# A change to a kernel

A Trainium2 kernel in raw Bass. Each change is traced through the code before it is run; then its result is given, and at the end why.

## The inputs

From the reference program:

~~~python
kernel_name = 'mk_gnn_resnorm_d2_gnn_r8_28f723'
~~~

The reference program's inputs, by name, type and shape:

~~~text
x: float32 [6250, 128]
src: int32 [100000]
dst: int32 [100000]
edge_weight: float32 [100000]
L0_gnn_W1: float32 [128, 128]
L0_gnn_b1: float32 [128]
L0_gnn_W2: float32 [256, 128]
L0_gnn_b2: float32 [128]
L0_gnn_W3: float32 [128, 128]
L0_gnn_b3: float32 [128]
L1_gnn_W: float32 [128, 128]
L1_gnn_b: float32 [128]
~~~

## The kernel

This version passes the check below. Parts that the changes do not touch are left out, as marked.

~~~python
import concourse.bass as bass
from concourse import mybir
from contextlib import ExitStack
P = 128
D = 128
N = 6250
E = 100000
H = -(-N // P)
NP = P * H
HX = -(-H // 4) * 4
GT = 4
GE = GT * P
TA = 2 * GT
PA = 98
T = PA * TA
EP = T * P
G = T // GT
# ... lines 18 to 25 stand in the diff
LASTE = E - (PA - 1) * EPA
CH = 7
CN = CH * P
NORM = [8, 8, 8, 8, 8, 6, 3]
NC = len(NORM)
XL = 16
NBK = H
SL = 3
CK = 2
FR = P
K = T // CK
GK = GT // CK
# ... lines 38 to 40 left out
NF = K
NPAIR = NF + NBK - 1
PU = 20
PL = 10
# ... lines 45 to 55 stand in the diff
THIRD = 1.0 / 3.0
NB = -(-H // GT)
LO = 64
# ... lines 59 to 66 stand in the diff
F32 = mybir.dt.float32
I32 = mybir.dt.int32
U8 = mybir.dt.uint8
BF = mybir.dt.bfloat16
def gnn_kernel(nc, x, src, dst, edge_weight, W1, b1, W2, b2, W3, b3, WL, bL, out):
    ds = bass.ds
    IOA = bass.IndirectOffsetOnAxis
    with ExitStack() as ctx:
        def sb(name, shape, dt=F32):
            return ctx.enter_context(nc.sbuf_tensor(name, shape, dt))
        def psum(name, shape):
            return ctx.enter_context(nc.psum_tensor(name, shape, F32))
        def sem(name):
            return ctx.enter_context(nc.semaphore(name))
        def dram(name, shape, dt=F32):
            return nc.dram_tensor(name, shape, dt, kind="Internal").ap()
        q_tab = dram("q_tab", [NP, D])
        seg_tab = dram("seg_tab", [EP, D])
        p_tab = dram("p_tab", [HX * P, D])
# ... lines 86 to 88 left out
        seg_row_tab = dram("seg_row_tab", [G, 2, GE], U8)
# ... lines 90 to 92 left out
        after = sb("after", [P, P])
# ... lines 94 to 98 left out
        iota_p = sb("iota_p", [P, 1])
        iota_f = sb("iota_f", [P, P])
        node_id = sb("node_id", [P, H])
        diff = sb("diff", [P, P])
# ... lines 103 to 111 stand in the diff
        is_last = sb("is_last", [P, 1])
# ... lines 113 to 130 left out
        qg = whole[:, 3 * HX * D:3 * HX * D + RING * GE].rearrange("p (r t d) -> p r t d", t=GT, d=D)
# ... lines 132 to 146 left out
        blk_t = sb("blk_t", [P, T])
        src_ti = sb("src_ti", [P, T], I32)
        late = sb("late", [P, 2, T])
        w_t, slot_t = late[:, 0, :], late[:, 1, :]
# ... lines 151 to 167 left out
        part = sb("part", [P, max(NORM), 6])
        mv = sb("mv", [P, H, 2])
        std = sb("std", [P, H])
# ... lines 171 to 185 stand in the diff
        begin = sb("begin", [NBK, 1])
# ... lines 187 to 193 left out
        slot_cols = slot_vals[:, :, :].rearrange("p k v -> p (k v)")
        run = sb("run", [P, 2, GE])
        run_e = sb("run_e", [P, UN, GT, D])
        l1 = lambda at, n: whole[:, at:at + n]
        loaded = l1(2 * GT * 132, PL * RW).rearrange("p (r w) -> p r w", w=RW)
        pick = l1(HX * D, 2 * CK * GK * SLOTS).rearrange("p (s j e) -> p s j e", s=2, j=CK)
        fat = l1(HX * D + 2 * GT * SLOTS, RR * RW).rearrange("p (r w) -> p r w", w=RW)
        node_hot = l1(HX * D, PS * SL * P).rearrange("p (r q n) -> p r q n", q=SL, n=P)
        later = junk[0:WIDE, :, :].rearrange("p t d -> p (t d)").bitcast(BF)[:, 0:2 * GK * FR].rearrange("p (s c j) -> p s c j", s=2, c=GK)
# ... lines 203 to 215 stand in the diff
        rel_rows = m1[:, :, :].rearrange("p a e -> p (a e)").bitcast(U8)
# ... lines 217 to 224 left out
        hot = [c for a in (win[:, :, :, :].rearrange("p a t d -> p (a t d)"), oh[:, :, :].rearrange("p a e -> p (a e)"),
# ... lines 226 to 228 left out
        m1_ps = psum("m1_ps", [P, 2, GE])
        z_ps = psum("z_ps", [P, 2, GE])
        t_ps = psum("t_ps", [P, 2, GE])
        s_ps = psum("s_ps", [P, 2, GE])
# ... lines 233 to 239 left out
        COUNT, MANY = GT * NBK, GT * NBK + GK * NBK
        firsts_bank, step_bank = s_ps[0:WIDE, 0, 0:K], s_ps[0:WIDE, 0, 0:K]
        begin_bank, passed_bank = s_ps[0:NBK, 1, 0:1], t_ps[:, 0, 0:NPAIR]
        fat_bank = [z_ps, t_ps]
# ... lines 244 to 250 stand in the diff
        pads_set = sem("pads_set")
        dst_ld, src_ld, w_ld, wt_ld = map(sem, ("dst_ld", "src_ld", "w_ld", "wt_ld"))
        x_ld = [sem(f"x_ld{k}") for k in range(-(-H // XL))]
        consts_a, consts = sem("consts_a"), sem("consts")
        dve_own, counted = sem("dve_own"), sem("counted")
# ... lines 256 to 259 left out
        src_ready, tr_out, tr_copied = sem("src_ready"), sem("tr_out"), sem("tr_copied")
# ... lines 261 to 264 left out
        tile_rows = [sem(f"tile_rows{k}") for k in range(len(edge_rows))]
# ... lines 266 to 276 stand in the diff
        turn_done, passed_ps, pairs_done, blocks_done = map(sem, ("turn_done", "passed_ps", "pairs_done", "blocks_done"))
        fat_zero = sem("fat_zero")
        q_ld = [sem(f"q_ld{s}") for s in range(RING)]
        oh_done, m1_done, relu1, z_done, relu2, run_done, t_done, run_ev = map(
            sem, ("oh_done", "m1_done", "relu1", "z_done", "relu2", "run_done", "t_done", "run_ev"))
# ... lines 282 to 286 left out
        rel_ready, perm_step, perm_ready, vals_ps, vals_in = map(sem, ("rel_ready", "perm_step", "perm_ready", "vals_ps", "vals_in"))
# ... lines 288 to 291 left out
        fat_st = [sem(f"fat_st{s}") for s in range(RR)]
# ... lines 293 to 295 left out
        def grp(i, r, n=UN):
# ... lines 297 to 311 stand in the diff
        node = lambda a: a.rearrange("(h p) d -> p h d", p=P)
        block = ctx.enter_context(nc.Block())
        @block.gpsimd
        def _(pool):
            nc.gpsimd.memset(ident[:], 0.0).then_inc(consts_a, 1)
            nc.gpsimd.memset(shift[:], 0.0).then_inc(consts_a, 1)
# ... lines 318 to 324 stand in the diff
            nc.gpsimd.iota(lasts[:, TA:TA + 1], pattern=[[0, 1]], base=0, channel_multiplier=TA, **kw).then_inc(consts, 1)
# ... lines 326 to 338 stand in the diff
                                    pattern=[[1, P]], channel_multiplier=-1).then_inc(consts, 1)
            nc.gpsimd.affine_select(out=shift[:], in_=shift[:], compare_op=ALU.not_equal, fill=1.0, base=-1,
                                    pattern=[[-1, P]], channel_multiplier=1).then_inc(consts, 1)
            nc.gpsimd.affine_select(out=corner[:], in_=corner[:], compare_op=ALU.not_equal, fill=1.0, base=1 - P,
                                    pattern=[[1, P]], channel_multiplier=P).then_inc(consts, 1)
            pool.wait_ge(consts, CONSTS - 1)
            nc.gpsimd.affine_select(out=diff[:], in_=ident[:], compare_op=ALU.not_equal, fill=-1.0, base=-1,
                                    pattern=[[1, P]], channel_multiplier=-1).then_inc(consts, 1)
# ... lines 347 to 350 left out
            for c in range(CH):
                k = c % len(edge_rows)
                pool.wait_ge(tile_found, c + 1)
                if c >= len(edge_rows):
                    pool.wait_ge(counted, c - len(edge_rows) + 1)
                for h in range(CH):
# ... lines 357 to 372 stand in the diff
            pool.wait_ge(fat_zero, 1)
            for k in range(K):
# ... lines 375 to 378 left out
                pool.indirect_dma_start(tab[:, :], IOA(ap=row_at[0:FR, k:k + 1], axis=0), fat[0:FR, k % RR, :], None).then_inc(fat_st[k % RR], 16)
        @block.sync
        def _(sp):
# ... lines 382 to 398 left out
            for a, sbuf in ((seg_row_tab[:, 0, :], rel_u8), (seg_row_tab[:, 1, :], cont_u8)):
                sp.dma_start(a.rearrange("(p q) e -> p q e", p=PA),
                             sbuf[:, :].rearrange("p (q e) -> p q e", e=GE)).then_inc(tabs_st, 16)
            sp.wait_ge(base_ld, 16)
            sp.dma_start(base_row[:, :], base_tab[:, :]).then_inc(base_ld, 16)
            for k in range(HX // GT):
                sp.wait_ge(pq_sb, 2 * k + 2)
# ... lines 406 to 414 stand in the diff
            bases = {}
            def windows(table, g):
                if g % 2 == 0:
                    _, bases[0] = nc.values_load_multi_w_load_instructions(
                        base_row[0:1, GT * g:GT * (g + 2)], engines=bass.OrderedEngineSet([mybir.EngineType.SP]), min_val=0, max_val=NP,
# ... lines 420 to 444 stand in the diff
                         rel_rows[:, 0:full_rows * P].rearrange("p (j e) -> p j e", e=P)).then_inc(rel_st, 16)
            sp.dma_start(rel_tab[full_rows * P:SL * K, :], rel_rows[0:SL * K - full_rows * P, full_rows * P:(full_rows + 1) * P]).then_inc(rel_st, 16)
# ... lines 447 to 486 left out
        def _(act):
# ... lines 488 to 543 left out
            def relu_2(i, r):
                s = r % 2
                act.wait_ge(z_done, grp(i, r) + 1)
                nc.scalar.activation(z_ps[:, s, :], z_ps[:, s, :], ACT.Relu, bias=bias[:, 2:3]).then_inc(relu2, 1)
            def run_copy(i, r):
                act.wait_ge(t_done, grp(i, r) + 1)
                if old(i, r - UN):
                    act.wait_ge(run_st[r % UN], 16 * i_of(i, r))
                nc.scalar.activation(run_e[:, r % UN, :, :], t_ps[:, r % 2, :].rearrange("p (t d) -> p t d", d=D), ACT.Copy).then_inc(run_ev, 1)
            def store(i, r):
# ... lines 554 to 573 stand in the diff
                nc.scalar.activation(std[:, cols], mv[:, cols, 1], ACT.Sqrt, bias=eps[:]).then_inc(std_done, 1)
# ... lines 575 to 632 left out
        def _(dve):
# ... lines 634 to 738 left out
            places(0, 0, SPLIT * CH, (SPLIT + 1) * CH)
            one_hots(range(SPLIT * CH))
            for c in range(SPLIT + 1, CH):
# ... lines 742 to 779 stand in the diff
                    dve.wait_ge(p_ps, HX // GT)
                    link(V.tensor_scalar(src_hi[:], src_ti[:, 0:T], 8, None, ALU.logical_shift_right))
                    V.tensor_scalar(vals[:, :, 0], rel_t[:], float(RELS), None, ALU.mult)
                if part == 1:
                    V.tensor_scalar(vals[:, :, 1], src_hi[:], 256.0, None, ALU.mult)
                    link(V.scalar_tensor_tensor(vals[:, :, 2], src_hi[:], -256.0, src_ti[:, 0:T], ALU.mult, ALU.add))
                if part == 2:
                    link(V.tensor_copy(w_hi, w_t[:]))
                    link(V.tensor_tensor(w_rest[:], w_t[:], w_hi, ALU.subtract))
# ... lines 789 to 828 stand in the diff
                if old(i, r - 2, RING):
                    dve.wait_ge(t_done, grp(i, r - 2, RING) + 1)
                first = 0.0
# ... lines 832 to 863 stand in the diff
# ... lines 864 to 866 left out
# ... lines 867 to 881 stand in the diff
                link(last)
                for h in range(NORM[c]):
                    last = V.bn_aggr(mv[:, norm_cols[c].start + h, :], part[:, h, :])
                last.then_inc(var_done, 1)
            def scales(n, c):
# ... lines 887 to 889 left out
# ... lines 890 to 896 stand in the diff
# ... lines 897 to 901 left out
            V.tensor_tensor_scan(total[:], lots[:], lots[:], 0.0, ALU.add, ALU.max).then_inc(sums_done, 1)
# ... lines 903 to 907 left out
            V.tensor_scalar(moved[:], moved[:], begin[:, :], None, ALU.add).then_inc(moved_done, 1)
            link(V.tensor_scalar(last_f[:], total[:, K - 1:K], begin[:, :], -1.0, ALU.add, ALU.add))
            link(V.tensor_scalar(last_i[:], last_f[:], 0.0, None, ALU.max))
            link(V.tensor_scalar(last_i[:], last_i[:], 7, None, ALU.logical_shift_right))
# ... lines 912 to 918 stand in the diff
            dve.wait_ge(rel_split, 1)
            V.scalar_tensor_tensor(slot_vals[:, :, 0], rel_f[:], -float(RELS), slot_vals[:, :, 0], ALU.mult, ALU.add).then_inc(rel_split, 1)
# ... lines 921 to 924 left out
            V.tensor_tensor(step_b[LO:WIDE, :], step_bank[LO:WIDE], step_hi[LO:WIDE], ALU.subtract).then_inc(step_done, 1)
# ... lines 926 to 1032 left out
        def _(pe):
# ... lines 1034 to 1118 left out
            for b in range(HX // GT):
                if b >= len(place_ps):
                    pe.wait_ge(p_ev, b - len(place_ps) + 1)
                for j in range(GT):
# ... lines 1123 to 1179 stand in the diff
            pe.wait_ge(tr_copied, 3)
            def second(i, r):
                s = r % 2
                pe.wait_ge(relu1, grp(i, r, RING) + 1)
                if old(i, r - 2, RING):
                    pe.wait_ge(run_done, grp(i, r - 2, RING) + 1)
                mm(z_ps[:, s, :], lhsT=w3[:], rhs=m1[:, s, :], start=True, stop=True).then_inc(z_done, 1)
            def by_edge(i, r):
                s = r % 2
                pe.wait_ge(run_done, grp(i, r, RING) + 1)
                if old(i, r - 2, RING):
                    pe.wait_ge(run_ev, grp(i, r - 2, RING) + 1)
                for j in range(GT):
# ... lines 1193 to 1209 stand in the diff
            mm(begin_bank, lhsT=after[0:NBK, 0:NBK], rhs=total[:, K - 1:K], start=True, stop=True).then_inc(begin_ps, 1)
            pe.wait_ge(moved_done, 1)
            mm(step_bank, lhsT=diff_w[:], rhs=moved[:], start=True, stop=True).then_inc(step_ps, 1)
            pe.wait_ge(turn_done, 1)
            pe.wait_ge(run_ev, G)
            mm(passed_bank, lhsT=ones[0:NBK, :], rhs=passed[:], start=True, stop=True).then_inc(passed_ps, 1)
# ... lines 1216 to 1295 left out
~~~

## The check

Each version is built for the chip and then run in the instruction-level simulator with its race detector on. The run must end, and the outputs must be finite and agree with the reference within bounds. A version can fail by a data race, a semaphore race, a deadlock, NaN or inf, wrong values, a read of memory that it has not written, or a refusal by the build. The simulator fills memory that was never written with NaN and refuses most reads of bytes that still belong to an earlier tile.

## Change 1, to the kernel above

~~~diff
--- before.py
+++ after.py
@@ -18,8 +18,8 @@
 UN = 4
 IT = G // UN
 RING = 3 * UN
-RB = 6
-LATE = 2
+RB = 3 * UN
+AHEAD = 3
 ITR = G // RING
 EPA = TA * P
 LASTN = N - (H - 1) * P
@@ -45,11 +45,9 @@
 PS = 5
 AHEAD = 4
 RR = 8
-SLOT_STEPS = 3
-SB = 4
-ST = SB * GT
+SLOT_STEPS = 5
+ST = 2 * GT
 NV = 6
-PERM_LAG = 6
 PERM_STEPS = 4
 RELS = 8192
 ROUND = 12582912.0
@@ -59,8 +57,8 @@
 WIDE = LO + NBK
 SPLIT = 4
 EPS = 1e-5
-WEIGHTS, CONSTS = 6, 14
-assert sum(NORM) == H and SPLIT * CH % GT == 0 and H == CH * CH and G % UN == 0 and NPAIR % PU == 0 and CK * P + (SL - 1) * NBK <= SL * FR and RR % (2 * GK) == 0 and G % SB == 0 and RING % SB == 0 and N < RELS and 0 < LASTE <= EPA and 0 < LASTN <= P
+WEIGHTS, CONSTS = 6, 13
+assert sum(NORM) == H and SPLIT * CH % GT == 0 and H == CH * CH and G % UN == 0 and NPAIR % PU == 0 and CK * P + (SL - 1) * NBK <= SL * FR and RR % (2 * GK) == 0 and G % 2 == 0 and RING % UN == 0 and UN % 2 == 0 and N < RELS and 0 < LASTE <= EPA and 0 < LASTN <= P
 ALU = mybir.AluOpType
 ACT = mybir.ActivationFunctionType
 AX_X = mybir.AxisListType.X
@@ -103,9 +101,8 @@
         scratch = sb("scratch", [P, NPAIR])
         after_b = sb("after_b", [P, P], BF)
         ones_b = sb("ones_b", [P, P], BF)
-        three_b = sb("three_b", [P, P], BF)
         unit_b = sb("unit_b", [P, GK * NBK], BF)
-        keep = sb("keep", [P, GK, NBK + 1])
+        keep = sb("keep", [P, 2 * GK, NBK + 1])
         after_w = sb("after_w", [NBK, WIDE])
         diff_w = sb("diff_w", [NBK, WIDE])
         step_b = sb("step_b", [WIDE, K], BF)
@@ -171,15 +168,15 @@
         rstd = sb("rstd", [P, H])
         shift_by = sb("shift_by", [P, H])
         eps = sb("eps", [P, 1])
-        row_bc = sb("row_bc", [P, RB, 2 * GE], U8)
+        row_bc = sb("row_bc", [P, UN, 2 * GE], U8)
         win = sb("win", [P, UN, GT, D])
         oh = sb("oh", [P, 2, GE])
         junk = sb("junk", [P, GT, P])
-        blk_oh = sb("blk_oh", [P, 2, GT, NBK], BF)
-        third = sb("third", [P, GK * NBK])
-        rows3 = sb("rows3", [P, GK, NBK + 1])
-        first_b = sb("first_b", [P, 2, GK, NBK + 1], BF)
-        _, picked = (scratch[:, k * GT * NBK:(k + 1) * GT * NBK].rearrange("p (t b) -> p t b", b=NBK) for k in range(2))
+        blk_oh = sb("blk_oh", [P, 4, GT, NBK], BF)
+        third = sb("third", [P, 2, GK * NBK])
+        rows3 = sb("rows3", [P, 2 * GK, NBK + 1])
+        first = sb("first", [P, 2 * GK, NBK + 1])
+        picked = scratch[:, 0:2 * GT * NBK].rearrange("p (t b) -> p t b", b=NBK)
         many = whole[0:NBK, 4 * HX * D:4 * HX * D + K]
         firsts, step_hi = (whole[0:WIDE, 4 * HX * D + k * K:4 * HX * D + (k + 1) * K] for k in (1, 2))
         lots, total, moved, passed = (whole[0:NBK, 3 * HX * D + k * NPAIR:3 * HX * D + k * NPAIR + (K, K, K, NPAIR)[k]] for k in range(4))
@@ -203,13 +200,15 @@
         row_at = sb("row_at", [P, K], I32)
         free0 = 2 * HX * D
         vals = l1(free0, T * NV // 2).bitcast(BF).rearrange("p (t v) -> p t v", v=NV)
-        row_hot = l1(free0 + T * NV // 2, ST * P // 2).bitcast(BF).rearrange("p (t r) -> p t r", r=P)
-        slot_hot = l1(free0 + T * NV // 2 + ST * P // 2, ST * SL * NV // 2).bitcast(BF).rearrange("p (t q v) -> p t q v", q=SL, v=NV)
-        free1 = free0 + T * NV // 2 + ST * P // 2 + ST * SL * NV // 2
+        row_hot = l1(free0 + T * NV // 2, ST * P).bitcast(BF).rearrange("p (s t r) -> p s t r", s=2, r=P)
+        slot_hot = l1(free0 + T * NV // 2 + ST * P, ST * SL * NV).bitcast(BF).rearrange("p (s t q v) -> p s t q v", s=2, q=SL, v=NV)
+        free1 = free0 + T * NV // 2 + ST * P + ST * SL * NV
         src_hi = l1(free1, T).bitcast(I32)
         w_rest = l1(free1 + T, T)
         slot_third, slot_row, slot_q = (l1(free1 + 2 * T + k * ST, ST) for k in range(3))
         q_hot = l1(free1 + 2 * T + 3 * ST, ST * SL).rearrange("p (t q) -> p t q", q=SL)
+        edge_oh = l1(HX * D, 4 * GE).rearrange("p (r e) -> p r e", e=GE)
+        edge_row = l1(HX * D + 4 * GE, RB * GE // 2).bitcast(U8).rearrange("p (r e) -> p r e", e=2 * GE)
         after_l1 = 3 * HX * D + 4 * NPAIR
         comb_i, rel_i = (l1(after_l1 + k * SL * K, SL * K).bitcast(I32) for k in range(2))
         rel_f = l1(after_l1 + 2 * SL * K, SL * K)
@@ -244,7 +243,7 @@
         sum_bank = [a[:, k, 0:D] for a in (m1_ps, z_ps, t_ps) for k in range(2)][:PS]
         VALS = MANY + GK
         VG = GK * SL * NV
-        vals_of = lambda s: s_ps[:, s, VALS:VALS + SB // 2 * VG]
+        vals_bank = s_ps[:, :, VALS:VALS + VG]
         rel_banks = [z_ps[:, 0, :], z_ps[:, 1, :], m1_ps[:, 0, :]]
         lasts_v = lambda c: s_ps[:, c % 2, 0:CH * (TA + 1)].rearrange("p (h k) -> p h k", k=TA + 1)
         end_ps, in_col_ps, col_full_ps = s_ps[:, 1, 0:H], s_ps[:, 0, 0:H], s_ps[:, 0, H:2 * H]
@@ -266,11 +265,10 @@
         start_done, start_next = sem("start_done"), sem("start_next")
         full_done, full_sum = sem("full_done"), sem("full_sum")
         places_done, hot_done, placed_ps, placed = map(sem, ("places_done", "hot_done", "placed_ps", "placed"))
-        row_ld = [sem(f"row_ld{s}") for s in range(RB)]
+        row_ld = [sem(f"row_ld{s}") for s in range(RB // 2)]
         win_ld = [sem(f"win_ld{s}") for s in range(UN)]
         p_ps, p_ev, p_st = map(sem, ("p_ps", "p_ev", "p_st"))
         blk_done, slot_ps, slot_step, slot_done, many_ev = map(sem, ("blk_done", "slot_ps", "slot_step", "slot_done", "many_ev"))
-        first_done, occ_ps = sem("first_done"), sem("occ_ps")
         xw_st = sem("xw_st")
         lots_done, firsts_ps, sums_done, begin_ps, moved_done, step_ps, step_done = map(
             sem, ("lots_done", "firsts_ps", "sums_done", "begin_ps", "moved_done", "step_ps", "step_done"))
@@ -297,15 +295,15 @@
             return n * i + r
         def i_of(i, r, n=UN):
             return n // UN * i + r // UN
+        def pair(i, w, n=RING):
+            return n // 2 * i + w
         def runs(i, r, n=UN):
             return not isinstance(i, int) or 0 <= n * i + r < G
         def old(i, r, n=UN):
             return not isinstance(i, int) or n * i + r >= 0
-        def turn_of(i, r):
-            return RING // SB * i + r // SB
-        ROWS0 = [len(range(r, G, RB)) for r in range(RB)]
+        ROWS0 = [len(range(r, G // 2, RB // 2)) for r in range(RB // 2)]
         WINS0 = [len(range(r, G, UN)) for r in range(UN)]
-        PAIRS0 = [16 * (ROWS0[r] + (IT if r < UN else 0)) for r in range(RB)] + [16 * GT * (WINS0[r] + IT) for r in range(UN)]
+        PAIRS0 = [16 * (ROWS0[r] + (IT if r < UN else 0)) for r in range(RB // 2)] + [16 * GT * (WINS0[r] + IT) for r in range(UN)]
         def batch(b):
             return range(b * GT, min(H, (b + 1) * GT))
         tiles = tab.rearrange("(f p) w -> f p w", p=P)
@@ -318,7 +316,6 @@
             nc.gpsimd.memset(corner[:], 0.0).then_inc(consts_a, 1)
             nc.gpsimd.memset(ones[:], 1.0).then_inc(consts_a, 1)
             nc.gpsimd.memset(eps[:], EPS).then_inc(consts_a, 1)
-            nc.gpsimd.memset(three_b[:], 0.0).then_inc(consts_a, 1)
             kw = dict(allow_small_or_imprecise_dtypes=True)
             nc.gpsimd.iota(chunk_at[:], pattern=[[CN, CH]], base=0, channel_multiplier=0, **kw).then_inc(consts, 1)
             nc.gpsimd.iota(iota_n[:], pattern=[[1, CN]], base=0, channel_multiplier=0, **kw).then_inc(consts, 1)
@@ -326,13 +323,11 @@
             nc.gpsimd.iota(node_id[:], pattern=[[P, H]], base=0, channel_multiplier=1, **kw).then_inc(consts, 1)
             nc.gpsimd.iota(iota_p[:], pattern=[[0, 1]], base=0, channel_multiplier=1, **kw).then_inc(consts, 1)
             nc.gpsimd.iota(iota_f[:], pattern=[[1, P]], base=0, channel_multiplier=0, **kw).then_inc(consts, 1)
-            pool.wait_ge(consts_a, 6)
+            pool.wait_ge(consts_a, 5)
             nc.gpsimd.affine_select(out=ident[:], in_=ident[:], compare_op=ALU.not_equal, fill=1.0, base=0,
                                     pattern=[[-1, P]], channel_multiplier=1).then_inc(consts, 1)
             nc.gpsimd.affine_select(out=is_last[:], in_=ones[:, 0:1], compare_op=ALU.is_ge, fill=0.0, base=1 - NBK,
                                     pattern=[[0, 1]], channel_multiplier=1).then_inc(consts, 1)
-            nc.gpsimd.affine_select(out=three_b[:], in_=three_b[:], compare_op=ALU.not_equal, fill=float(SL), base=0,
-                                    pattern=[[-1, P]], channel_multiplier=1).then_inc(consts, 1)
             nc.gpsimd.affine_select(out=after_b[:], in_=ones[:], compare_op=ALU.is_gt, fill=0.0, base=0,
                                     pattern=[[1, P]], channel_multiplier=-1).then_inc(consts, 1)
             nc.gpsimd.affine_select(out=after[:], in_=ones[:], compare_op=ALU.is_gt, fill=0.0, base=0,
@@ -357,16 +352,17 @@
                     pool.indirect_dma_start(edge_rows[k][:, h, :], None, dst_tab[:, :],
                                             IOA(ap=tile_i[:, c * CH + h:c * CH + h + 1], axis=0)).then_inc(tile_rows[k], 16)
             pool.wait_ge(q_st, 16 * (HX // GT))
-            pool.wait_ge(tr_copied, 1)
-            for g in range(G):
-                if g >= RING:
-                    pool.wait_ge(m1_done, g - RING + 1)
-                for j in range(GT):
-                    t = GT * g + j
-                    pool.indirect_dma_start(qg[:, g % RING, j, :], None, q_tab[:, :], IOA(ap=src_ti[:, t:t + 1], axis=0)).then_inc(q_ld[g % RING], 16)
+            pool.wait_ge(p_ev, HX // GT)
+            for u in range(G // 2):
+                if u >= AHEAD:
+                    pool.wait_ge(m1_done, 2 * (u - AHEAD) + 2)
+                for g in (2 * u, 2 * u + 1):
+                    for j in range(GT):
+                        t = GT * g + j
+                        pool.indirect_dma_start(qg[:, g % RING, j, :], None, q_tab[:, :], IOA(ap=src_ti[:, t:t + 1], axis=0)).then_inc(q_ld[g % RING], 16)
             for s in range(UN):
                 pool.wait_ge(run_st[s], 16 * IT)
-            pool.wait_ge(vals_ps, G)
+            pool.wait_ge(vals_ps, G // 2)
             for h in range(H):
                 pool.indirect_dma_start(rows[:, h, :], None, seg_tab[:, :],
                                         IOA(ap=end_i[:, h:h + 1], axis=0)).then_inc(seg_ld[chunk_of[h]], 16)
@@ -406,9 +402,10 @@
                 b = min(H, (k + 1) * GT)
                 sp.dma_start(node(q_tab[k * GT * P:b * P, :]), q_sb[:, k * GT:b, :]).then_inc(q_st, 16)
             sp.wait_ge(tabs_st, 32)
-            def rows0(g):
-                sp.dma_start(row_bc[:, g % RB, :], seg_row_tab.rearrange("g a e -> g (a e)")[g:g + 1, :]
-                             .to_broadcast([P, 2 * GE])).then_inc(row_ld[g % RB], 16)
+            def rows0(u):
+                a = 2 * u % RB
+                sp.dma_start(edge_row[:, a:a + 2, :].rearrange("p s e -> p (s e)"), seg_row_tab.rearrange("(u s) a e -> u (s a e)", s=2)[u:u + 1, :]
+                             .to_broadcast([P, 4 * GE])).then_inc(row_ld[u % (RB // 2)], 16)
             def rows1(g):
                 sp.dma_start(row_bc[:, g % UN, 0:GK * SLOTS], rel_tab.rearrange("(g k) e -> g (k e)", k=GK * SL)[g:g + 1, :]
                              .to_broadcast([P, GK * SLOTS])).then_inc(row_ld[g % UN], 16)
@@ -420,25 +417,26 @@
                         skip_runtime_bounds_check_because="a count of segments opened before a tile is below the count of nodes")
                 for j in range(GT):
                     sp.dma_start(win[:, g % UN, j, :], table[ds(bases[0][GT * (g % 2) + j], P), :]).then_inc(win_ld[g % UN], 16)
-            sp.wait_ge(counted, CH)
-            for r in range(RB):
-                rows0(r)
             for b in range(HX // GT):
                 sp.wait_ge(p_ev, b + 1)
                 sp.dma_start(p_tab.rearrange("(h p) d -> p h d", p=P)[:, b * GT:(b + 1) * GT, :], p_sb[:, b * GT:(b + 1) * GT, :]).then_inc(p_st, 16)
             sp.wait_ge(p_st, 16 * (HX // GT))
             sp.wait_ge(base_ld, 32)
-            for r in range(UN):
-                windows(p_tab, r)
-            for g in range(G + LATE):
-                if g + UN < G:
-                    sp.wait_ge(m1_done, g + 1)
+            rows0(0)
+            for g in range(UN):
+                windows(p_tab, g)
+            for u in range(1, RB // 2):
+                rows0(u)
+            for v in range(G // 2 + 2):
+                if 2 * v + UN < G:
+                    sp.wait_ge(m1_done, 2 * v + 2)
                     sp.sem_inc(sp_waited, 1)
-                    windows(p_tab, g + UN)
-                if LATE <= g and g - LATE + RB < G:
-                    sp.wait_ge(run_done, g - LATE + 1)
+                    for g in (2 * v + UN, 2 * v + UN + 1):
+                        windows(p_tab, g)
+                if v >= 2 and 2 * (v - 2) + RB < G:
+                    sp.wait_ge(run_done, 2 * (v - 2) + 2)
                     sp.sem_inc(sp_waited, 1)
-                    rows0(g - LATE + RB)
+                    rows0(v - 2 + RB // 2)
             sp.wait_ge(rel_rows_done, len(rel_banks))
             full_rows = SL * K // P
             sp.dma_start(rel_tab[0:full_rows * P, :].rearrange("(j p) e -> p j e", p=P),
@@ -554,20 +552,29 @@
                 act.wait_ge(run_ev, grp(i, r) + 1)
                 act.dma_start(seg_tab.rearrange("(g t e) d -> g e t d", e=P, t=GT)[ds(grp(i, r), 1)].rearrange("a e t d -> (a e) t d"),
                               run_e[:, r % UN, :, :]).then_inc(run_st[r % UN], 16)
-            def many_copy(i, r):
-                act.wait_ge(slot_done, grp(i, r) + 1)
-                nc.scalar.activation(many[:, ds(GK * grp(i, r), GK)], s_ps[0:NBK, r % 2, MANY:MANY + GK], ACT.Copy).then_inc(many_ev, 1)
-            def step0(i, r):
-                for part, lag in ((relu_1, 2), (relu_2, 3), (run_copy, 4), (many_copy, 2), (store, 4)):
-                    if runs(i, r - lag):
-                        part(i, r - lag)
-            for r in range(UN):
-                step0(0, r)
-            with act.Fori(1, IT) as i:
-                for r in range(UN):
-                    step0(i, r)
-            for r in range(4):
-                step0(IT, r)
+            def many_copy(i, w):
+                act.wait_ge(slot_done, pair(i, w, UN) + 1)
+                nc.scalar.activation(many[:, ds(2 * GK * pair(i, w, UN), 2 * GK)].rearrange("p (s c) -> p s c", s=2),
+                                     s_ps[0:NBK, :, MANY:MANY + GK], ACT.Copy).then_inc(many_ev, 1)
+            def step0(i, w):
+                for h in range(2):
+                    for part, lag in ((relu_1, 1), (relu_2, 2)):
+                        if runs(i, 2 * (w - lag)):
+                            part(i, 2 * (w - lag) + h)
+                if runs(i, 2 * (w - 1)):
+                    many_copy(i, w - 1)
+                for h in range(2):
+                    if runs(i, 2 * (w - 3)):
+                        run_copy(i, 2 * (w - 3) + h)
+                        store(i, 2 * (w - 3) + h)
+            for i in range(2):
+                for w in range(UN // 2):
+                    step0(i, w)
+            with act.Fori(2, IT) as i:
+                for w in range(UN // 2):
+                    step0(i, w)
+            for w in range(3):
+                step0(IT, w)
             def roots(n, c):
                 act.wait_ge(var_done, n * NC + c + 1)
                 cols = norm_cols[c]
@@ -742,38 +749,39 @@
                 count(c)
             places(1, SPLIT * CH, H, H)
             one_hots(range(SPLIT * CH, H))
-            def one_hot(i, r):
-                s = r % 2
-                dve.wait_ge(row_ld[r % RB], 16 * (RING // RB * i + r // RB + 1))
-                if old(i, r - 2, RING):
-                    dve.wait_ge(m1_done, grp(i, r - 2, RING) + 1)
-                V.tensor_scalar(oh[:, s, :], row_bc[:, r % RB, 0:GE], iota_p[:], None, ALU.is_equal).then_inc(oh_done, 1)
-            def block_hot(i, r):
-                s = r % 2
-                if old(i, r - 2, RING):
-                    dve.wait_ge(slot_ps, grp(i, r - 2, RING) + 1)
-                V.tensor_tensor(blk_oh[:, s, :, :], iota_f[:, 0:NBK].unsqueeze(1).to_broadcast([P, GT, NBK]),
-                                blk_t[:, ds(GT * grp(i, r, RING), GT)].unsqueeze(2).to_broadcast([P, GT, NBK]), ALU.is_equal).then_inc(blk_done, 1)
-            def rows_of(i, r):
-                s = r % 2
-                dve.wait_ge(slot_ps, grp(i, r, RING) + 1)
-                V.tensor_scalar(third[:], s_ps[:, s, COUNT:COUNT + GK * NBK], THIRD, ROUND, ALU.mult, ALU.add).then_inc(slot_step, 1)
-            def firsts_of(i, r):
-                step = SLOT_STEPS * grp(i, r, RING)
+            def one_hot(i, w):
+                dve.wait_ge(row_ld[w % (RB // 2)], 16 * (i + w // (RB // 2) + 1))
+                if old(i, 2 * w - UN, RING):
+                    dve.wait_ge(m1_done, 2 * pair(i, w - 2) + 2)
+                a, b = 2 * w % 4, 2 * w % RB
+                V.tensor_scalar(edge_oh[:, a:a + 2, :], edge_row[:, b:b + 2, 0:GE], iota_p[:], None, ALU.is_equal).then_inc(oh_done, 1)
+            def block_hot(i, w):
+                a = 2 * w % 4
+                if old(i, 2 * w - UN, RING):
+                    dve.wait_ge(slot_ps, pair(i, w - 2) + 1)
+                V.tensor_tensor(blk_oh[:, a:a + 2, :, :].rearrange("p s t b -> p (s t) b"), iota_f[:, 0:NBK].unsqueeze(1).to_broadcast([P, 2 * GT, NBK]),
+                                blk_t[:, ds(2 * GT * pair(i, w), 2 * GT)].unsqueeze(2).to_broadcast([P, 2 * GT, NBK]), ALU.is_equal).then_inc(blk_done, 1)
+            def slots_of(i, w):
+                step = SLOT_STEPS * pair(i, w)
+                a = 2 * w % 4
+                dve.wait_ge(slot_ps, pair(i, w) + 1)
+                V.tensor_scalar(third[:, :, :], s_ps[:, :, COUNT:COUNT + GK * NBK], THIRD, ROUND, ALU.mult, ALU.add).then_inc(slot_step, 1)
                 dve.wait_ge(slot_step, step + 1)
-                V.tensor_scalar(rows3[:, :, 1:], third[:, :].rearrange("p (c b) -> p c b", b=NBK), ROUND, None, ALU.subtract
+                V.tensor_scalar(rows3[:, :, 1:], third[:, :, :].rearrange("p s (c b) -> p (s c) b", b=NBK), ROUND, float(SL), ALU.subtract, ALU.mult
                                 ).then_inc(slot_step, 1)
                 dve.wait_ge(slot_step, step + 2)
-                if old(i, r - 2, RING):
-                    dve.wait_ge(occ_ps, grp(i, r - 2, RING) + 1)
-                V.tensor_tensor_scan(first_b[:, r % 2, :, :].rearrange("p c b -> p (c b)"), keep[:, :, :].rearrange("p c b -> p (c b)"),
-                                     rows3[:, :, :].rearrange("p c b -> p (c b)"), 0.0, ALU.mult, ALU.add).then_inc(first_done, 1)
-            def slots_of(i, r):
-                s = r % 2
-                dve.wait_ge(occ_ps, grp(i, r, RING) + 1)
-                V.tensor_tensor(picked[:, :, :], s_ps[:, s, 0:GT * NBK].rearrange("p (t b) -> p t b", b=NBK), blk_oh[:, s, :, :], ALU.mult).then_inc(slot_step, 1)
-                dve.wait_ge(slot_step, SLOT_STEPS * grp(i, r, RING) + SLOT_STEPS)
-                V.tensor_reduce(slot_t[:, ds(GT * grp(i, r, RING), GT)], picked[:, :, :], axis=AX_X, op=ALU.add).then_inc(slot_done, 1)
+                V.tensor_tensor_scan(first[:, :, :].rearrange("p c b -> p (c b)"), keep[:, :, :].rearrange("p c b -> p (c b)"),
+                                     rows3[:, :, :].rearrange("p c b -> p (c b)"), 0.0, ALU.mult, ALU.add).then_inc(slot_step, 1)
+                dve.wait_ge(slot_step, step + 3)
+                for s in range(2):
+                    last = V.tensor_tensor(picked[:, GT * s:GT * (s + 1), :].rearrange("p (c t) b -> p c t b", t=CK),
+                                           s_ps[:, s, 0:GT * NBK].rearrange("p (c t b) -> p c t b", t=CK, b=NBK),
+                                           first[:, GK * s:GK * (s + 1), 0:NBK].unsqueeze(2).to_broadcast([P, GK, CK, NBK]), ALU.add)
+                last.then_inc(slot_step, 1)
+                dve.wait_ge(slot_step, step + 4)
+                V.tensor_tensor(picked[:, :, :], picked[:, :, :], blk_oh[:, a:a + 2, :, :].rearrange("p s t b -> p (s t) b"), ALU.mult).then_inc(slot_step, 1)
+                dve.wait_ge(slot_step, step + 5)
+                V.tensor_reduce(slot_t[:, ds(2 * GT * pair(i, w), 2 * GT)], picked[:, :, :], axis=AX_X, op=ALU.add).then_inc(slot_done, 1)
             def values_split(part):
                 w_hi, w_mid = vals[:, :, 3], vals[:, :, 4]
                 if part == 0:
@@ -789,40 +797,31 @@
                 if part == 3:
                     link(V.tensor_copy(w_mid, w_rest[:]))
                     link(V.tensor_tensor(vals[:, :, 5], w_rest[:], w_mid, ALU.subtract))
-            def batch_of_slots(i, r):
-                return slot_t[:, ds(ST * turn_of(i, r), ST)]
-            def slot_thirds(i, r):
-                dve.wait_ge(slot_done, grp(i, r, RING) + SB)
-                V.tensor_scalar(slot_third[:], batch_of_slots(i, r), -1.0, THIRD, ALU.add, ALU.mult).then_inc(perm_step, 1)
-            def slot_rows(i, r):
-                dve.wait_ge(perm_step, PERM_STEPS * turn_of(i, r) + 1)
+            def slots_placed(i, w):
+                step = PERM_STEPS * pair(i, w)
+                s = w % 2
+                at = slot_t[:, ds(ST * pair(i, w), ST)]
+                dve.wait_ge(slot_done, pair(i, w) + 1)
+                V.tensor_scalar(slot_third[:], at, -1.0, THIRD, ALU.add, ALU.mult).then_inc(perm_step, 1)
+                dve.wait_ge(perm_step, step + 1)
                 V.tensor_scalar(slot_row[:], slot_third[:], ROUND, ROUND, ALU.add, ALU.subtract).then_inc(perm_step, 1)
-            def slot_columns(i, r):
-                dve.wait_ge(perm_step, PERM_STEPS * turn_of(i, r) + 2)
-                V.scalar_tensor_tensor(slot_q[:], slot_row[:], -float(SL), batch_of_slots(i, r), ALU.mult, ALU.add).then_inc(perm_step, 1)
-            def slot_hots(i, r):
-                dve.wait_ge(perm_step, PERM_STEPS * turn_of(i, r) + 3)
+                dve.wait_ge(perm_step, step + 2)
+                V.scalar_tensor_tensor(slot_q[:], slot_row[:], -float(SL), at, ALU.mult, ALU.add).then_inc(perm_step, 1)
+                if old(i, 2 * (w - 2), RING):
+                    dve.wait_ge(vals_ps, pair(i, w - 2) + 1)
+                V.tensor_tensor(row_hot[:, s, :, :], iota_f[:, :].unsqueeze(1).to_broadcast([P, ST, P]),
+                                slot_row[:, :].unsqueeze(2).to_broadcast([P, ST, P]), ALU.is_equal)
+                dve.wait_ge(perm_step, step + 3)
                 V.tensor_tensor(q_hot[:, :, :], iota_f[:, 0:SL].unsqueeze(1).to_broadcast([P, ST, SL]),
                                 slot_q[:, :].unsqueeze(2).to_broadcast([P, ST, SL]), ALU.is_equal).then_inc(perm_step, 1)
-            def slot_values(i, r):
-                dve.wait_ge(perm_step, PERM_STEPS * turn_of(i, r) + 4)
-                if old(i, r - SB, RING):
-                    dve.wait_ge(vals_ps, SB * turn_of(i, r))
-                V.tensor_tensor(slot_hot[:, :, :, :], vals[:, ds(ST * turn_of(i, r), ST), :].unsqueeze(2).to_broadcast([P, ST, SL, NV]),
-                                q_hot[:, :, :].unsqueeze(3).to_broadcast([P, ST, SL, NV]), ALU.mult)
-            def group_rows(i, r):
-                k = r % SB
-                if old(i, r - SB, RING):
-                    dve.wait_ge(vals_ps, grp(i, r - SB, RING) + 1)
-                V.tensor_tensor(row_hot[:, GT * k:GT * (k + 1), :], iota_f[:, :].unsqueeze(1).to_broadcast([P, GT, P]),
-                                slot_row[:, GT * k:GT * (k + 1)].unsqueeze(2).to_broadcast([P, GT, P]), ALU.is_equal).then_inc(perm_ready, 1)
-            def values_sum(i, r, s):
-                dve.wait_ge(vals_ps, grp(i, r, RING) + SB - 1 + s)
-                of_turn = slot_cols[:, ds(2 * SL * GK * SB * turn_of(i, r), 2 * SL * GK * SB)]
-                V.tensor_reduce(of_turn.rearrange("p (m s c) -> p m s c", s=2, c=2 * SL * GK)[:, :, s, :],
-                                vals_of(s).rearrange("p (m c v) -> p m c v", m=SB // 2, v=NV // 2), axis=AX_X, op=ALU.add).then_inc(vals_in, 1)
-            def turns(i, r):
-                return r % SB == 0 and runs(i, r, RING)
+                dve.wait_ge(perm_step, step + 4)
+                V.tensor_tensor(slot_hot[:, s, :, :, :], vals[:, ds(ST * pair(i, w), ST), :].unsqueeze(2).to_broadcast([P, ST, SL, NV]),
+                                q_hot[:, :, :].unsqueeze(3).to_broadcast([P, ST, SL, NV]), ALU.mult).then_inc(perm_ready, 1)
+            def values_sum(i, w):
+                dve.wait_ge(vals_ps, pair(i, w) + 1)
+                n = 2 * SL * GK
+                V.tensor_reduce(slot_cols[:, ds(2 * n * pair(i, w), 2 * n)].rearrange("p (s c) -> p s c", s=2),
+                                vals_bank.rearrange("p s (c v) -> p s c v", v=NV // 2), axis=AX_X, op=ALU.add).then_inc(vals_in, 1)
             def scan(i, r):
                 s = r % 2
                 dve.wait_ge(relu2, grp(i, r, RING) + 1)
@@ -832,32 +831,20 @@
                 if old(i, r - 1, RING):
                     dve.wait_ge(run_done, grp(i, r, RING))
                     first = run[:, 1 - s, GE - 1:GE]
-                V.tensor_tensor_scan(run[:, s, :], row_bc[:, r % RB, GE:2 * GE], z_ps[:, s, :], first, ALU.mult, ALU.max).then_inc(run_done, 1)
-            def step0(i, r):
-                b = r - PERM_LAG
-                if runs(i, r - 1, RING):
-                    one_hot(i, r - 1)
-                if runs(i, r - 4, RING):
-                    scan(i, r - 4)
-                if runs(i, r - 2, RING):
-                    slots_of(i, r - 2)
-                if runs(i, r - 1, RING):
-                    rows_of(i, r - 1)
-                for bank in range(2):
-                    if turns(i, b - SB + 1 - bank):
-                        values_sum(i, b - SB + 1 - bank, bank)
-                if runs(i, r - 1, RING):
-                    firsts_of(i, r - 1)
-                if runs(i, r, RING):
-                    block_hot(i, r)
-                if turns(i, b):
-                    slot_thirds(i, b)
-                    slot_rows(i, b)
-                    slot_columns(i, b)
-                    slot_hots(i, b)
-                    slot_values(i, b)
-                if runs(i, b, RING):
-                    group_rows(i, b)
+                V.tensor_tensor_scan(run[:, s, :], edge_row[:, r % RB, GE:2 * GE], z_ps[:, s, :], first, ALU.mult, ALU.max).then_inc(run_done, 1)
+            def step0(i, w):
+                if runs(i, 2 * (w - 1), RING):
+                    slots_of(i, w - 1)
+                if runs(i, 2 * (w - 3), RING):
+                    values_sum(i, w - 3)
+                if runs(i, 2 * (w - 2), RING):
+                    for h in range(2):
+                        scan(i, 2 * (w - 2) + h)
+                if runs(i, 2 * (w + 1), RING):
+                    one_hot(i, w + 1)
+                    block_hot(i, w + 1)
+                if runs(i, 2 * (w - 1), RING):
+                    slots_placed(i, w - 1)
             V.memset(after_w[:], 0.0)
             link(V.memset(diff_w[:], 0.0))
             for a in (0, LO):
@@ -867,15 +854,18 @@
             by_tile(2, [rel_t[:, :]])
             link(V.tensor_scalar(blk_i[:], src_ti[:, 0:T], 7, None, ALU.logical_shift_right))
             link(V.tensor_copy(blk_t[:], blk_i[:]))
-            for r in range(RING):
-                step0(0, r)
-                if r < PERM_LAG - 2:
-                    values_split(r)
+            for k in range(4):
+                values_split(k)
+            dve.wait_ge(p_st, 16 * (HX // GT))
+            one_hot(0, 0)
+            block_hot(0, 0)
+            for w in range(RING // 2):
+                step0(0, w)
             with dve.Fori(1, ITR) as i:
-                for r in range(RING):
-                    step0(i, r)
-            for r in range(G - RING * ITR + PERM_LAG + SB + 1):
-                step0(ITR, r)
+                for w in range(RING // 2):
+                    step0(i, w)
+            for w in range((G - RING * ITR) // 2 + 3):
+                step0(ITR, w)
             def moments(c, v):
                 for h in range(NORM[c]):
                     last = V.bn_stats(part[:, h, :], v[:, h, :])
@@ -890,7 +880,7 @@
                 V.scalar_tensor_tensor(shift_by[:, cols], mv[:, cols, 0], -1.0, rstd[:, cols], ALU.mult, ALU.mult).then_inc(rstd_done, 1)
             dve.wait_ge(m1_done, G)
             dve.wait_ge(t_done, G)
-            dve.wait_ge(many_ev, G)
+            dve.wait_ge(many_ev, G // 2)
             link(V.tensor_scalar(many[:], many[:], 1.0, THIRD, ALU.add, ALU.mult))
             V.tensor_scalar(lots[:], many[:], ROUND, ROUND, ALU.add, ALU.subtract).then_inc(lots_done, 1)
             dve.wait_ge(lots_done, 1)
@@ -912,7 +902,7 @@
             link(V.tensor_copy(last_f[:], last_i[:]))
             link(V.tensor_tensor(turn[:], last_f[:], iota_p[0:NBK, :], ALU.add))
             V.tensor_scalar(passed[:], iota_n[0:NBK, 0:NPAIR], turn[:, :], None, ALU.is_gt).then_inc(turn_done, 1)
-            dve.wait_ge(vals_in, 2 * G // SB)
+            dve.wait_ge(vals_in, G // 2)
             link(V.tensor_copy(comb_i[:], slot_vals[:, :, 0]))
             link(V.tensor_scalar(rel_i[:], comb_i[:], RELS.bit_length() - 1, None, ALU.logical_shift_right))
             V.tensor_copy(rel_f[:], rel_i[:]).then_inc(rel_split, 1)
@@ -1123,57 +1113,54 @@
                     h = b * GT + j
                     last = nc.tensor.transpose(place_ps[b % len(place_ps)][:, j * P:(j + 1) * P], compact_T[0][:, h * P:(h + 1) * P], ident[:])
                 last.then_inc(p_ps, 1)
-            def values(i, r):
-                k, s = r % SB, r % 2
-                behind = grp(i, r + PERM_LAG - 2, RING) + 1
+            def values(i, w):
+                behind = pair(i, w + 1) + 1
                 if isinstance(i, int):
-                    behind = min(G, behind)
+                    behind = min(G // 2, behind)
                 pe.wait_ge(slot_done, behind)
                 pe.wait_ge(many_ev, behind)
-                if old(i, r - SB, RING):
-                    pe.wait_ge(vals_in, 2 * turn_of(i, r) - 1 + s)
-                pe.wait_ge(perm_ready, grp(i, r, RING) + 1)
-                of_chunk = vals_of(s)[:, k // 2 * VG:(k // 2 + 1) * VG].rearrange("p (c v) -> p c v", c=GK)
-                for c in range(GK):
-                    for j in range(CK):
-                        t = GT * k + CK * c + j
-                        last = mm(of_chunk[:, c, :], lhsT=row_hot[:, t, :], rhs=slot_hot[:, t, :, :].rearrange("p q v -> p (q v)"),
-                                  start=j == 0, stop=j == CK - 1)
+                if old(i, 2 * (w - 1), RING):
+                    pe.wait_ge(vals_in, pair(i, w - 1) + 1)
+                pe.wait_ge(perm_ready, pair(i, w) + 1)
+                for s in range(2):
+                    of_chunk = vals_bank[:, s, :].rearrange("p (c v) -> p c v", c=GK)
+                    for c in range(GK):
+                        for j in range(CK):
+                            t = GT * s + CK * c + j
+                            last = mm(of_chunk[:, c, :], lhsT=row_hot[:, w % 2, t, :], rhs=slot_hot[:, w % 2, t, :, :].rearrange("p q v -> p (q v)"),
+                                      start=j == 0, stop=j == CK - 1)
                 last.then_inc(vals_ps, 1)
-            def slots(i, r):
-                s = r % 2
-                pe.wait_ge(blk_done, grp(i, r, RING) + 1)
-                if old(i, r - 2, RING):
-                    pe.wait_ge(slot_done, grp(i, r - 2, RING) + 1)
-                    pe.wait_ge(many_ev, grp(i, r - 2, RING) + 1)
-                by_chunk = blk_oh[:, s, :, :].rearrange("p (c t) b -> p t c b", t=CK)
-                flat = blk_oh[:, s, :, :].rearrange("p t b -> p (t b)")
-                occ = s_ps[:, s, 0:GT * NBK]
-                count = s_ps[:, s, COUNT:COUNT + GK * NBK].rearrange("p (c b) -> p c b", b=NBK)
-                mm(count, lhsT=ones_b[:], rhs=by_chunk[:, 0], start=True, stop=False)
-                mm(count, lhsT=ones_b[:], rhs=by_chunk[:, 1], start=False, stop=False)
-                mm(count, lhsT=ones_b[:], rhs=unit_b[:, :].rearrange("p (c b) -> p c b", b=NBK), start=False, stop=True)
-                for c in range(GK):
-                    for j in range(CK):
-                        mm(s_ps[0:NBK, s, MANY + c:MANY + c + 1], lhsT=blk_oh[:, s, CK * c + j, :], rhs=ones_b[:, 0:1], start=j == 0, stop=j == CK - 1)
-                mm(occ, lhsT=after_b[:], rhs=flat, start=True, stop=False)
-                mm(occ.rearrange("p (c t b) -> p t c b", t=CK, b=NBK)[:, 1], lhsT=ones_b[:], rhs=by_chunk[:, 0], start=False, stop=False).then_inc(slot_ps, 1)
-            def firsts_added(i, r):
-                s = r % 2
-                pe.wait_ge(first_done, grp(i, r, RING) + 1)
-                occ = s_ps[:, s, 0:GT * NBK].rearrange("p (c t b) -> p c t b", t=CK, b=NBK)
-                mm(occ, lhsT=three_b[:], rhs=first_b[:, s, :, 0:NBK].unsqueeze(2).to_broadcast([P, GK, CK, NBK]), start=False, stop=True).then_inc(occ_ps, 1)
+            def slots(i, w):
+                pe.wait_ge(blk_done, pair(i, w) + 1)
+                if old(i, 2 * (w - 1), RING):
+                    pe.wait_ge(slot_done, pair(i, w - 1) + 1)
+                    pe.wait_ge(many_ev, pair(i, w - 1) + 1)
+                for s in range(2):
+                    hot = blk_oh[:, 2 * w % 4 + s, :, :]
+                    by_chunk = hot.rearrange("p (c t) b -> p t c b", t=CK)
+                    flat = hot.rearrange("p t b -> p (t b)")
+                    occ = s_ps[:, s, 0:GT * NBK]
+                    count = s_ps[:, s, COUNT:COUNT + GK * NBK].rearrange("p (c b) -> p c b", b=NBK)
+                    mm(count, lhsT=ones_b[:], rhs=by_chunk[:, 0], start=True, stop=False)
+                    mm(count, lhsT=ones_b[:], rhs=by_chunk[:, 1], start=False, stop=False)
+                    mm(count, lhsT=ones_b[:], rhs=unit_b[:, :].rearrange("p (c b) -> p c b", b=NBK), start=False, stop=True)
+                    for c in range(GK):
+                        for j in range(CK):
+                            mm(s_ps[0:NBK, s, MANY + c:MANY + c + 1], lhsT=hot[:, CK * c + j, :], rhs=ones_b[:, 0:1], start=j == 0, stop=j == CK - 1)
+                    mm(occ, lhsT=after_b[:], rhs=flat, start=True, stop=False)
+                    last = mm(occ.rearrange("p (c t b) -> p t c b", t=CK, b=NBK)[:, 1], lhsT=ones_b[:], rhs=by_chunk[:, 0], start=False, stop=True)
+                last.then_inc(slot_ps, 1)
             def gathered(i, r):
                 s = r % 2
                 pe.wait_ge(q_ld[r % RING], 16 * GT * (i + r // RING + 1))
                 pe.wait_ge(win_ld[r % UN], 16 * GT * (i_of(i, r, RING) + 1))
-                pe.wait_ge(oh_done, grp(i, r, RING) + 1)
+                pe.wait_ge(oh_done, pair(i, r // 2) + 1)
                 if old(i, r - 2, RING):
                     pe.wait_ge(relu1, grp(i, r - 2, RING) + 1)
                 for j in range(GT):
                     c = slice(j * P, (j + 1) * P)
                     mm(m1_ps[:, s, c], lhsT=qg[:, r % RING, j, :], rhs=ident[:], start=True, stop=False)
-                    last = mm(m1_ps[:, s, c], lhsT=win[:, r % UN, j, :], rhs=oh[:, s, c], start=False, stop=True)
+                    last = mm(m1_ps[:, s, c], lhsT=win[:, r % UN, j, :], rhs=edge_oh[:, r % UN, c], start=False, stop=True)
                 last.then_inc(m1_done, 1)
             pe.wait_ge(late_ld, 32)
             pe.wait_ge(placed, H)
@@ -1193,17 +1180,22 @@
                     c = slice(j * P, (j + 1) * P)
                     last = nc.tensor.transpose(t_ps[:, s, c], run[:, s, c], ident[:])
                 last.then_inc(t_done, 1)
-            def step0(i, r):
-                for part, lag in ((gathered, 2), (firsts_added, 2), (values, PERM_LAG + 1), (slots, 1), (second, 3), (by_edge, 4)):
-                    if runs(i, r - lag, RING):
-                        part(i, r - lag)
-            for r in range(RING):
-                step0(0, r)
+            def step0(i, w):
+                for part, lag in ((gathered, 0), (second, 1), (by_edge, 2)):
+                    if runs(i, 2 * (w - lag), RING):
+                        for h in range(2):
+                            part(i, 2 * (w - lag) + h)
+                if runs(i, 2 * (w - 2), RING):
+                    values(i, w - 2)
+                if runs(i, 2 * w, RING):
+                    slots(i, w)
+            for w in range(RING // 2):
+                step0(0, w)
             with pe.Fori(1, ITR) as i:
-                for r in range(RING):
-                    step0(i, r)
-            for r in range(G - RING * ITR + PERM_LAG + 1):
-                step0(ITR, r)
+                for w in range(RING // 2):
+                    step0(i, w)
+            for w in range((G - RING * ITR) // 2 + 2):
+                step0(ITR, w)
             pe.wait_ge(lots_done, 1)
             mm(firsts_bank, lhsT=after_w[:], rhs=lots[:], start=True, stop=True).then_inc(firsts_ps, 1)
             pe.wait_ge(sums_done, 1)
~~~

### Trace

1. Hunks in order.
 - Constants: RB 6 to 12, LATE gone, `AHEAD = 3` added. SLOT_STEPS 5, ST 8, SB and PERM_LAG gone. CONSTS 13.
 - Buffers: three_b gone; keep, rows3, third and blk_oh doubled; row_bc 4 deep; first is fp32; picked covers 392 columns of scratch; row_hot and slot_hot double-buffered; edge_oh and edge_row in `whole`.
 - PSUM: vals_bank is columns 296 to 331 of both s_ps banks.
 - Semaphores: row_ld has 6; first_done and occ_ps gone.
 - Pool: gathers by pair, behind p_ev. SP: rows0 by pair. ACT, DVE and PE loops by pair. Final counts G // 2.

2. Constants. T = 784, G = 196, 98 pairs, ITR = 16, IT = 49, H = 49, HX = 52. The later context line `AHEAD = 4` overrides 3. Pair u then waits for m1_done of pair u-4, while its qg slots belonged to pair u-6, so the wait is stricter than needed.
 consts increments: chunk_at, iota_n, lasts, node_id, iota_p, iota_f, ident, is_last, after_b, after, shift, corner make 12, which is `CONSTS - 1`; diff makes 13. consts_a: ident, shift, corner, ones, eps make 5. Both agree.

3. Space in `whole`. edge_oh is 6656 to 8704; edge_row adds 3072 words (12 x 1024 bytes) to 11776, below free0 = 13312. vals 2352, row_hot 1024, slot_hot 144, then 1616 words end at 18448, below qg at 19968. qg ends at 26112, below many at 26624. picked needs 392 of NPAIR = 440. The PSUM end, 332, is under 512.
 What earlier occupied 6656 to 11776 is in left-out lines. DVE waits p_st before `one_hot(0, 0)`, and SP waits p_st before rows0, which orders both against the p_sb store.

4. Does the pool gather still follow the write of src_ti? `tr_copied, 1` became `p_ev, HX // GT`. The lines that write src_ti and increment p_ev are left out, as are the PE transposes behind tr_copied. The printed lines cannot settle it, so it remains a risk.

5. Row slots. Pair u = 6i+w uses `row_ld[w % 6]` with count 16*(u//6+1). For w = 6 the wait is 16*(i+2) on slot 0, correct. SP at v = 2 waits run_done 2, then loads pair 6 into slot 0. The last is v = 93, pair 97. Reuse follows both scans of the old pair, and its one_hot ran earlier. Windows: v = 0 waits m1_done 2 and loads groups 4 and 5 into slots 0 and 1; v = 95 loads 194 and 195. Both counts close.

6. DVE chain. slots_of increments slot_step for third, rows3, first, the second add and the product: five, with each dependent reader waiting. slots_placed has four perm_step increments, also matched. row_hot is written after step+2 and before slot_hot, whose perm_ready is later on the same FIFO; vals_ps of pair w-2 protects the slot. blk_oh slot 2w % 4 waits slot_ps of pair w-2, and DVE has already waited slot_step step+5 for its product of that pair.
 keep and rows3 column 0 are initialised in left-out lines.

7. Arithmetic. rows3 = rounded rows times 3; scanned with keep it gives 3 times the first row, formerly supplied through three_b. The product with blk_oh and the reduction then yield slot_t. slot_cols takes 24 columns per pair, 98*24 = 2352 = SL*K*2. Shapes: vals_bank `p s (c v)` is [128, 2, 12, 3] into [128, 2, 12]. Each tensor_tensor has at most one PSUM input, the number the Trainium skill's PSUM page allows VectorE.

8. has_written. In slots, the count group ends before the MANY groups, and these before occ; the second occ matmul adds with bits set. values opens and closes each chunk in turn. The PSUM page says a first matmul clears the whole bank's bits over its quadrants; no accumulation is open at those points.

9. PE against readers of s_ps. At PE step w, values(w-2) waits slot_done and many_ev for pair w-1, plus vals_in of pair w-3. Then slots(w) follows. DVE step w+1 reads pair w in slots_of only after slot_ps = w+1, and values_sum(w-2) runs after that. The next PE write, values(w-1), waits slot_done w+1, many_ev w+1 and vals_in w-1. No PE write meets a read.

10. ACT against DVE on s_ps. After `slot_done`, many_copy(w-1) reads partitions 0 to 48 of both banks, columns 294 and 295. DVE goes on to values_sum(w-3), reading columns 296 to 331 of the same banks, with vals_ps already met. Nothing orders these two reads. The PSUM page says reads against reads collide on the chip too. In the replaced code, r = 9 reads values in bank 0 while many_copy(7) reads bank 1, so they were apart. No bytes are written, and a detector of conflicting accesses normally needs a write; the printed lines do not say whether a read pair is reported.

11. Deadlock. PE step w: gathered(w) needs relu1(w-1), first in ACT step w; second(w-1) needs scan(w-2), in DVE step w, behind slots_of(w-1) and values_sum(w-3), both fed by PE step w-1. scan(w-2) needs relu2(w-2), from z_done of PE step w-1, and t_done of pair w-3, same step. values(w-2) needs slots_of(w-1), DVE step w, and many_copy(w-1), ACT step w. one_hot(w+1) is in DVE step w and needs m1 of pair w-1. No cycle appears.

12. Ends. ACT w = 0 to 2 at i = 49 finishes relu_2 at w = 1 and run_copy of pair 97 at w = 2. For symbolic i and w = 0, run_copy uses r = -6, slot 2, wait 16*(i-2), correct. PE w = 3 at i = 16 runs values(97), with `behind` held to 98; DVE w = 4 runs values_sum(97). vals_ps, vals_in and many_ev each end at 98, matching G // 2. PAIRS0 keeps six row entries and four window entries.

13. Weighing. The counts, slots, matmul groups and pair arithmetic agree. Two risks remain: the concurrent ACT and DVE reads in step 10, which would be a bank conflict if reads are counted, and the src_ti order in step 4. The riskiest new PE access is values(w-2) into both s_ps banks, closed by its waits on slot_done, many_ev and vals_in. The forecast is a pass, with a bank conflict as the likeliest failure.

Verdict before the run: it passes the check (chance of passing: 66 in 100).

### Result

The version failed with a data race.

~~~text
PsumBankConflict: PSUM bank conflict (core 0): Activation READ(s_ps) and the earlier DVE READ(s_ps) both use PSUM bank 6, partitions 0-31, and nothing orders them: the earlier instruction is DVE instruction #252 and engine Activation is only synchronized with DVE instructions through #251.
Prior Instruction I-19809 : DVE TensorReduce wait:S[vals_ps]>=1 out=[dt.float32@slot_vals_set:[[2352, 128], [1, 24]]] in=[dt.float32@s_ps_set+296:[[1024, 128], [512, 2], [3, 12], [1, 3]]] op=AluOpType.add axis=AxisListType.X  update:S[vals_in]++1
Current Instruction I-18136 : ACT Activation wait:S[slot_done]>=3 out=[dt.float32@whole_set+26632:[[28160, 49], [1, 4]]] in=[dt.float32@s_ps_set+294:[[1024, 49], [512, 2], [1, 2]], 0, 1, 0] func=ActivationFunctionType.Copy  update:S[many_ev]++1
~~~

## Trying a fix

Step 10 found it. In the message, DVE #252 is `values_sum` of pair 0 (`vals_ps` 1, from column 296); ACT is `many_copy` of pair 2 (`slot_done` 3, column 294), synchronized through #251. `values_sum` must wait for that copy's `many_ev`.

~~~diff
--- before.py
+++ after.py
@@ -819,4 +819,8 @@
                                 q_hot[:, :, :].unsqueeze(3).to_broadcast([P, ST, SL, NV]), ALU.mult).then_inc(perm_ready, 1)
             def values_sum(i, w):
+                copied = pair(i, w + 2) + 1
+                if isinstance(i, int):
+                    copied = min(G // 2, copied)
+                dve.wait_ge(many_ev, copied)
                 dve.wait_ge(vals_ps, pair(i, w) + 1)
                 n = 2 * SL * GK
~~~

`values_sum(w - 3)` now follows `many_copy(w - 1)`, and the next copy waits for a `slot_done` later in DVE's queue, so both directions are ordered. That copy needs only PE step w-1 and earlier DVE work, so no cycle appears. The minimum holds the tail at 98. The remaining risk is a hidden fault in left-out lines, such as the `src_ti` order or reused space in `whole`. Chance of passing: 66 in 100.

The patched version passed the check.

The pass supports the added wait, with this program simulated and not run on a chip. It cures the fault: each sum now follows the copy that raced with it and, while copies remain, comes before the next one. Given up is the overlap of `values_sum` with `many_copy` of the pair two later. The code shows another place: calling `values_sum` ahead of `slots_of`, if the `slot_ps` wait moves ahead of it too.

## Why change 1 failed

Two engines may not use one bank and 32-partition quadrant unordered, and two reads count; the message and the PSUM page give this rule. Before the change, neighbouring groups took opposite banks, PE's `many_ev` waits put earlier copies before the sum, and the next copy in the sum's bank waited for a later `slot_done`.

A chip could give wrong results too, if the two reads overlap in time: the PSUM page measured `PSUM_COLLISION` for ScalarE-read with VectorE-read, and says that colliding readers mostly get wrong data.

The trace in hindsight. Step 10 found the exact pair, then let it go: "a detector of conflicting accesses normally needs a write; the printed lines do not say whether a read pair is reported". The first half was assumed, and it is false of this check: the message reports two reads. The check's list does not name a bank conflict, but the PSUM page includes reads against reads, as step 10 had just repeated. That was enough to forecast a failure. Step 13 then demoted it to "if reads are counted".

Step 9 covers only PE writes, so its close left the reader pair open. These numbers hold on a recount: 98 pairs in step 2, column 332 and 18448 in step 3, and 2352 in step 7.

Step 4's question about `src_ti` is not shown to be a fault: the patch does not touch that wait, and the patched version passed the simulator.

To carry over. When a change widens or moves a PSUM access, recheck every other engine's access to the same banks and 32-partition quadrants, reads included. An instruction queued after the one that increments a semaphore is not, by that increment alone, ordered before the work which that semaphore releases on another engine.
